# A change to a kernel

A Trainium2 kernel in raw Bass. Each change is traced through the code before it is run; then its result is given, and at the end why.

## The inputs

From the reference program:

~~~python
kernel_name = 'mk_hybrid_d1_jaxref_r8_3d8558'
~~~

The reference program's inputs, by name, type and shape:

~~~text
L0_attn_a_x: float32 [2, 2048, 128]
L0_attn_a_wq: float32 [1, 128, 128]
L0_attn_a_wk: float32 [1, 128, 128]
L0_attn_a_wv: float32 [1, 128, 128]
L0_attn_a_wo: float32 [1, 128, 128]
L0_attn_b_Wq: float32 [128, 1024]
L0_attn_b_Wk: float32 [128, 1024]
L0_attn_b_Wv: float32 [128, 1024]
L0_attn_b_Wf: float32 [128, 1024]
L0_attn_b_Wb: float32 [128, 16]
L0_attn_b_A_log: float32 [16]
L0_attn_b_dt_bias: float32 [1024]
L0_attn_b_Wg: float32 [128, 1024]
L0_attn_b_bg: float32 [1024]
L0_attn_b_Wo: float32 [1024, 128]
L0_attn_b_norm_w: float32 [64]
L0_ffn_W_r: float32 [128, 128]
L0_ffn_W_k: float32 [128, 128]
L0_ffn_W_v: float32 [128, 128]
L0_ffn_mu_r: float32 [128]
L0_ffn_mu_k: float32 [128]
~~~

## The kernel

This version passes the check below. Parts that the changes do not touch are left out, as marked.

~~~python
from contextlib import ExitStack
import numpy as np
import concourse.bass as bass
from concourse import mybir
F32 = mybir.dt.float32
F32R = mybir.dt.float32r
ALU = mybir.AluOpType
ACT = mybir.ActivationFunctionType
AX = mybir.AxisListType
P = 128
B, T, C = 2, 2048, 128
NT = T // P
GT = 4
G = GT * P
NG = T // G
H, D = 16, 64
HD = H * D
NP = H // 2
# ... lines 19 to 88 left out
def qkv_phase(nc, io, X, const, qk_hi, qk_lo, V):
    ctx = ExitStack()
    with ctx:
        sb = lambda name, shape, dt=F32: ctx.enter_context(nc.sbuf_tensor("qkv_" + name, shape, dt))
        sem = lambda name: ctx.enter_context(nc.semaphore("qkv_" + name))
        psum = lambda name: ctx.enter_context(nc.psum_tensor("qkv_" + name, [P, G], F32))
# ... lines 95 to 123 left out
        GROUPS = B * NG
# ... lines 125 to 128 left out
        def exists(g):
            return not isinstance(g.m, int) or 0 <= g.m < GROUPS
# ... lines 131 to 134 left out
        block = ctx.enter_context(nc.Block())
# ... lines 136 to 307 left out
def attention_phase(nc, io, X, const, qk_hi, qk_lo, V, w5_hi, w5_lo, ffn_weights, tables, next_norm):
    ctx = ExitStack()
    with ctx:
        sb = lambda name, shape, dt=F32: ctx.enter_context(nc.sbuf_tensor("at_" + name, shape, dt))
        sem = lambda name: ctx.enter_context(nc.semaphore("at_" + name))
# ... lines 313 to 315 left out
        PARTS = 10
        WIDTH = 5 * HD // (B * PARTS)
# ... lines 318 to 325 left out
        total = sb("total", [P, 2, 2])
        o_n = sb("o_n", [P, 2, P])
        oT = sb("oT", [P, 2, P])
        s_ps = ctx.enter_context(nc.psum_tensor("at_s_ps", [P, T], F32))
        t_ps = [ctx.enter_context(nc.psum_tensor(f"at_t_ps{k}", [P, G], F32)) for k in range(2)]
        o_ps = [ctx.enter_context(nc.psum_tensor(f"at_o_ps{k}", [P, G], F32)) for k in range(2)]
# ... lines 332 to 343 left out
        block = ctx.enter_context(nc.Block())
# ... lines 345 to 369 left out
        JOB = {job: k for k, job in enumerate(jobs)}
        def ring(b, job):
            k = JOB[job]
# ... lines 373 to 375 left out
        def copy_probs(eng, copy, b, n, j):
            k, before = ring(b, ("probs", n, j))
# ... lines 378 to 400 left out
        def _(eng):
# ... lines 402 to 411 left out
            def split_w5(b, k):
                eng.wait_ge(w5_loaded[k % 2], 16 * (b * (PARTS // 2) + k // 2 + 1))
                part = bass.ds((b * PARTS + k) * WIDTH, WIDTH)
                eng.tensor_copy(w5_hi[:, part], w5_raw[:, k % 2, :]).then_inc(w5_hi_done, 1)
                eng.wait_ge(w5_hi_done, b * PARTS + k + 1)
                eng.tensor_tensor(w5_lo[:, part], w5_raw[:, k % 2, :], w5_hi[:, part].bitcast(F32),
# ... lines 418 to 427 left out
        def _(eng):
# ... lines 429 to 445 left out
            def wait_bank(b, job):
                k, before = ring(b, job)
# ... lines 448 to 456 left out
            def values(b, n, j):
                N = b * NT + n
                k, before = ring(b, ("probs", n, j))
# ... lines 460 to 465 left out
                for t in range(min(GT, n + 1 - j * GT)):
# ... lines 467 to 471 left out
                    elif t == GT - 1:
# ... lines 473 to 477 left out
            def project_o(b, n):
                k, before = ring(b, ("oT", n, 0))
# ... lines 480 to 504 left out
        def _(eng):
# ... lines 506 to 521 left out
            def sum_rows(b, n):
                N = b * NT + n
                eng.wait_ge(exp_ready, b * BLK[NT] + BLK[n + 1] + CREDIT)
                eng.tensor_reduce(total[:, n % 2, 0:1], psums[:, n % 2, 0:blocks(n)], AX.X, ALU.add).then_inc(total_step, 1)
                eng.wait_ge(total_step, 2 * N + 1)
                eng.reciprocal(total[:, n % 2, 1:2], total[:, n % 2, 0:1]).then_inc(total_step, 1)
            def copy_oT(b, n):
                k, before = ring(b, ("oT", n, 0))
                eng.wait_ge(t_full[k], before + 1)
                eng.tensor_copy(oT[:, n % 2, :], t_ps[k][:, 0:P]).then_inc(t_read[k], 1)
            def residual(b, n):
                k, before = ring(b, ("wo", n, 0))
# ... lines 534 to 539 left out
            for b in range(B):
                maxima(b, 0)
                maxima(b, 1)
                for n in range(NT + 2):
# ... lines 544 to 556 left out
                    if b == B - 1 and n == NT - 2:
                        k, before = ring(b, ("wo", GT - 1, 0))
# ... lines 559 to 561 left out
        def _(eng):
            def exponentials(b, n):
                N = b * NT + n
                eng.wait_ge(ntop_step, 2 * N + 2)
                if n >= 2:
                    k, before = ring(b, ("probs", n - 2, blocks(n - 2) - 1))
# ... lines 568 to 574 left out
            def scale_o(b, n):
# ... lines 576 to 578 left out
                eng.activation(o_n[:, n % 2, :], o_ps[n % 2][:, 0:P], ACT.Copy, scale=total[:, n % 2, 1:2]).then_inc(o_ready, 1)
# ... lines 580 to 624 left out
def ffn_phase(nc, X, const, weights, norm, name, out=None, tables=None, next_norm=None):
    normed = 2
    wr, wk_hi, wk_lo, wv = weights.wr, weights.wk_hi, weights.wk_lo, weights.wv
    ctx = ExitStack()
    with ctx:
        sb = lambda what, shape, dt=F32: ctx.enter_context(nc.sbuf_tensor(name + what, shape, dt))
        sem = lambda what: ctx.enter_context(nc.semaphore(name + what))
        psum = lambda what: ctx.enter_context(nc.psum_tensor(name + what, [P, G], F32))
# ... lines 633 to 649 left out
        GROUPS = B * NG
# ... lines 651 to 654 left out
        def exists(g):
            return not isinstance(g.m, int) or 0 <= g.m < GROUPS
# ... lines 657 to 662 left out
        block = ctx.enter_context(nc.Block())
# ... lines 664 to 716 left out
        def _(eng):
# ... lines 718 to 734 left out
            def square(g):
# ... lines 736 to 739 left out
                eng.activation(k_act[:, g.b, :], k_pos[:, g.b, :], ACT.Square).then_inc(k_act_ready, 1)
            def slot(g):
# ... lines 742 to 746 left out
                if tables is not None and isinstance(g.m, int):
                    if g.m < 2:
                        tables.scalar_heads(eng, range(g.m * H // 2, (g.m + 1) * H // 2))
                    elif GROUPS - 2 <= g.m < GROUPS:
                        half = g.m - (GROUPS - 2)
                        tables.scalar_pairs(eng, range(half * NP // 2, (half + 1) * NP // 2))
                    elif g.m == GROUPS:
# ... lines 754 to 798 left out
PROJ = [("k", 0), ("k", 1), ("v", 0), ("v", 1), ("q", 0), ("q", 1), ("f", 0), ("f", 1), ("g", 0), ("g", 1)]
W = B * P
# ... lines 801 to 803 left out
def place_of(h):
    return (h % 2) * (NP // 2) + h // 4, slice((h // 2) % 2 * D, ((h // 2) % 2 + 1) * D)
def chunk(c):
    return slice(c * L, (c + 1) * L)
def w5_part(dst, w5, k):
    kind, half = PROJ[k // 2]
    if kind not in "fg":
        return dst, w5[:, k * HALF:(k + 1) * HALF]
    base, odd, part = PROJ.index((kind, 0)) * G, half, k % 2
    src = w5[:, base + part * G:base + (part + 1) * G].rearrange("c (j o d) -> c j o d", j=4, o=2)
    return dst.rearrange("c (j d) -> c j d", j=4), src[:, :, odd, :]
class Ring:
    def __init__(self, jobs, has, steps, banks):
        self.banks = banks
        self.place = {}
        had = [0] * banks
        for m in steps:
            for job in jobs:
                if has(m, job):
                    bank = len(self.place) % banks
                    self.place[m, job] = bank, had[bank]
                    had[bank] += 1
    def turn(self, m, job):
        return self.place[m, job]
class LinearTables:
    def __init__(self, io, const, sb, sem):
        self.io, self.const = io, const
        self.rate = sb("lt_rate", [P, H])
        self.rate_col = sb("lt_rate_col", [P, NP])
# ... lines 833 to 838 left out
    def make_room(self, nc, sb):
        with ExitStack() as whole:
            self.w_out = whole.enter_context(nc.sbuf_tensor("lt_w_out", [P, NP, P], F32))
        self.w_out_lo = sb("lt_w_out_lo", [P, NP, P], F32R)
        self.w_out_hi = sb("lt_w_out_hi", [P, NP, P], F32R)
        self.w_beta = sb("lt_w_beta", [P, H])
        self.norm_w = sb("lt_norm_w", [P, 1])
        self.bias_f = sb("lt_bias_f", [P, NP])
        self.bias_g = sb("lt_bias_g", [P, NP])
        self.decay = sb("lt_decay", [P, H, L])
        self.decay_q = sb("lt_decay_q", [P, NP, L])
        self.decay_k = sb("lt_decay_k", [P, H])
        self.decay_s = sb("lt_decay_s", [P, NP])
# ... lines 852 to 855 left out
        self.spread = sb("lt_spread", [P, NP, P], F32R)
        self.parts = sb("lt_parts", [P, B, P], F32R)
        self.state = sb("lt_state", [P, B, NP, D])
    def sync_rates(self, eng):
        src = self.io["a_log"].rearrange("(o n) -> o n", o=1).broadcast_to([P, H])
        eng.dma_start(self.rate[:, :], src).then_inc(self.rates_loaded, 16)
        for half in range(2):
            src = self.io["a_log_pairs"][half:half + 1, :].broadcast_to([D, NP])
            eng.dma_start(self.rate_col[half * D:(half + 1) * D, :], src).then_inc(self.rates_loaded, 16)
    LOADS = 15
    def sync(self, eng):
        io, loaded = self.io, self.loaded
        for half in range(2):
            rows = slice(half * D, (half + 1) * D)
            for odd in range(2):
                chunks = slice(odd * NP // 2, (odd + 1) * NP // 2)
                for row, where in (("dt_bias", self.bias_f), ("bg", self.bias_g)):
                    src = io[row].rearrange("(i h o d) -> d h o i", h=2, o=2, d=D)
                    eng.dma_start(where[rows, chunks], src[:, half, odd, :], allow_slow_non_contiguous=True).then_inc(loaded, 16)
                src = io["w_out"].rearrange("(i h o d) m -> d h o i m", h=2, o=2, d=D)
                eng.dma_start(self.w_out[rows, chunks, :], src[:, half, odd, :, :]).then_inc(loaded, 16)
# ... lines 877 to 879 left out
    def scalar_rates(self, eng):
# ... lines 881 to 883 left out
        for c in range(2):
            for where, at in ((self.lag, C_LAG), (self.strict, C_STRICT)):
                eng.activation(where[chunk(c), :], self.const[chunk(c), at + c * L:at + (c + 1) * L], ACT.Copy).then_inc(self.rate_step, 1)
# ... lines 887 to 898 left out
    def scalar_rest(self, eng):
        for c, left in enumerate((C_LAG + L, C_LEFT)):
            eng.activation(self.decay_k[chunk(c), :], self.rate[chunk(c), :], ACT.Exp,
                           scale=self.const[chunk(c), left:left + 1]).then_inc(self.decay_exp, 1)
# ... lines 903 to 915 left out
    def gpsimd_selectors(self, eng):
        eng.wait_ge(self.cleared, 7)
        for r in range(2):
            for low in range(2):
                rows = slice(low * D, (low + 1) * D)
# ... lines 921 to 934 left out
class LastFfn:
# ... lines 936 to 948 left out
    GROUPS = B * NG
# ... lines 950 to 1028 left out
    def square(self, eng, g):
# ... lines 1030 to 1034 left out
        eng.activation(self.k_act[:, g % 2, :], self.k_pos[:, g % 2, :], ACT.Square).then_inc(self.k_act_ready, 1)
    def clear(self, eng):
        eng.memset(self.xT[:, :, 0:1], 0.0).then_inc(self.set_up, 1)
    def low_part(self, eng, g):
        eng.wait_ge(self.hi_ready, g + 1)
        eng.tensor_tensor(self.x_lo[:, g % 2, :], self.xT[:, g % 2, :], self.x_hi[:, g % 2, :].bitcast(F32), ALU.subtract).then_inc(self.lo_ready, 1)
    def roots(self, eng, g):
        self.norm.inverse_roots(eng, Tile(0, g))
def linear_phase(nc, X, const, w5_hi, w5_lo, tables, norm, next_norm, weights, out):
    ctx = ExitStack()
    with ctx:
        sb = lambda what, shape, dt=F32: ctx.enter_context(nc.sbuf_tensor("la_" + what, shape, dt))
        sem = lambda what: ctx.enter_context(nc.semaphore("la_" + what))
        psum = lambda what: ctx.enter_context(nc.psum_tensor("la_" + what, [P, G], F32))
        w_beta, bias_f, bias_g = tables.w_beta, tables.bias_f, tables.bias_g
        decay, decay_q, decay_k, decay_s = tables.decay, tables.decay_q, tables.decay_k, tables.decay_s
        mhalf, ones, zeros, pick, spread = tables.mhalf, tables.ones, tables.zeros, tables.pick, tables.spread
        parts, state = tables.parts, tables.state
        ident = const[:, C_IDENT:C_IDENT + P]
        xn = norm.xn
        xT = sb("xT", [P, W])
        x_hi = sb("x_hi", [P, 2, W], F32R)
        x_lo = sb("x_lo", [P, 2, W], F32R)
        qT = sb("qT", [P, NP, W])
        f = sb("f", [P, NP, W])
        kT = sb("kT", [P, B, NP, P])
        qdT = sb("qdT", [P, B, NP, P])
        pT = sb("pT", [P, H, L])
        faded = sb("faded", [P, B, NP, D])
        u = sb("u", [P, NP, W])
# ... lines 1065 to 1070 stand in the diff
        ssk = sb("ssk", [P, B * H])
# ... lines 1072 to 1081 stand in the diff
        s_ps = [psum(f"s_ps{c}") for c in range(2)]
        full, read = bank_sems(sem, "full", BANKS), bank_sems(sem, "read", BANKS)
        names = ("xt_ready xlo_ready beta_ready qsq_ready ksq_ready usq_ready ksq_summed ssk_ready coef_step vb_ready kd_ready "
                 "qd_first qd_second faded_first faded_second o_full u_ready ug_ready scale_step attended recalled w_hi_ready w_lo_ready "
                 "uhi_ready ulo_ready").split()
        s = {n: sem(n) for n in names}
        up_full, up_read = bank_sems(sem, "up_full", 2), bank_sems(sem, "up_read", 2)
        k, v = [None, None], [None, None]
        with ExitStack() as keys_and_values:
            for odd in range(2):
                for where, what in ((k, "k"), (v, "v")):
                    where[odd] = keys_and_values.enter_context(nc.sbuf_tensor(f"la_{what}{odd}", [P, B, HD], F32))
        ffn = LastFfn(nc, X, const, weights, next_norm, out,
                      lambda what, shape, dt=F32: ctx.enter_context(nc.sbuf_tensor("f2_" + what, shape, dt)),
                      lambda what: ctx.enter_context(nc.semaphore("f2_" + what)),
                      {"xt": s_ps[1], "k": s_ps[0], "r": o_ps[0], "o": o_ps[1]})
        def exists(m):
            return 0 <= m < NT
        def has(m, job):
            if job == "xt":
                return exists(m + 2)
            if job in ("su", "sT", "sB", "y", "yt") or job[0] == "b" and job != "be":
                return exists(m - 1)
            if job in ("be", "s00", "s01") or job[0] in "kqv":
                return exists(m + 1)
# ... lines 1107 to 1113 stand in the diff
        def free(eng, m, job):
            bank, before = ring.turn(m, job)
            if before:
                eng.wait_ge(read[bank], before)
            return bank
        def written(eng, m, job):
            bank, before = ring.turn(m, job)
            eng.wait_ge(full[bank], before + 1)
            return bank
        def taken(eng, m, job):
            bank, before = ring.turn(m, job)
            eng.wait_ge(read[bank], before + 1)
        def tile(b):
            return slice(b * P, (b + 1) * P)
        def part(b, c):
            return slice(b * P + c * L, b * P + (c + 1) * L)
        def by_head(ap):
            return ap.rearrange("p (h d) -> p h d", d=D)
        def over_d(ap):
            return ap.unsqueeze(2).broadcast_to([P, H, D])
        def two(bank):
            return ps[bank][:, :].rearrange("p (r t) -> p r t", r=2)
        def four(where):
            return where[:, :].rearrange("p (r t) -> p r t", r=4)
        def decay_queries(eng, m, b):
            taken(eng, m - 1, "q3")
            if m > 0:
                eng.wait_ge(s["o_full"], B * (m - 1) + b + 1)
            by_chunk = lambda ap: ap.rearrange("p r (c t) -> p r c t", c=2)
            eng.tensor_tensor(by_chunk(qdT[:, b, :, :]), by_chunk(qT[:, :, tile(b)]),
                              decay_q[:, :, :].unsqueeze(2).broadcast_to([P, NP, 2, L]), ALU.mult).then_inc(s["qd_second" if b else "qd_first"], 1)
        block = ctx.enter_context(nc.Block())
        @block.tensor
        def _(eng):
# ... lines 1148 to 1153 left out
            def betas(n):
                bank = free(eng, n - 1, "be")
# ... lines 1156 to 1164 left out
            def by_token(m, job):
                n, b, half = m + 1, int(job[1]) // 2, int(job[1]) % 2
                if job == "k0":
                    eng.wait_ge(s["xlo_ready"], n + 1)
                bank = free(eng, m, job)
                at = (AT_K if job[0] == "k" else AT_V) + half * G
                three(ps[bank][:, :], (x_hi[:, n % 2, tile(b)], x_lo[:, n % 2, tile(b)]),
                      (w5_hi[:, at:at + G], w5_lo[:, at:at + G])).then_inc(full[bank], 1)
            def by_feature(m, job):
                n = m + 1 if job[0] == "q" else m
                bank = free(eng, m, job)
                for r in range(2):
                    at = {"q": AT_Q, "f": AT_F, "g": AT_G}[job[0]] + (2 * int(job[1]) + r) * P
                    mm = three(ps[bank][:, r * W:(r + 1) * W], (w5_hi[:, at:at + P], w5_lo[:, at:at + P]),
                               (x_hi[:, n % 2, :], x_lo[:, n % 2, :]))
                mm.then_inc(full[bank], 1)
            def turn_k(m, b):
                for half in range(2):
                    taken(eng, m, f"k{2 * b + half}")
                banks = [free(eng, m, f"kT{2 * b + c}") for c in range(2)]
                for r in range(NP):
                    for c, bank in enumerate(banks):
                        mm = eng.transpose(ps[bank][:, r * L:(r + 1) * L], k[(m + 1) % 2][chunk(c), b, r * P:(r + 1) * P], ident[chunk(c), chunk(c)])
                        if r == NP - 1:
                            mm.then_inc(full[bank], 1)
            def scores(m, b):
                for job in ("kT2", "kT3") if b else ("kT0", "kT1", "q3"):
                    taken(eng, m - 1, job)
                at = scored(m, b)
                banks = [free(eng, at, f"s{b}{odd}") for odd in range(2)]
                for r in range(NP):
                    for c in range(2):
                        for odd, bank in enumerate(banks):
                            rows = slice(odd * D, (odd + 1) * D)
                            mm = eng.matmul(ps[bank][chunk(c), r * L:(r + 1) * L], kT[rows, b, r, chunk(c)], qT[rows, r, part(b, c)],
                                            start=True, stop=True)
                            if r == NP - 1 and c == 1:
                                mm.then_inc(full[bank], 1)
            def attend(m, b, turn):
                if turn == 0:
# ... lines 1205 to 1207 left out
                    for odd in range(2):
                        taken(eng, scored(m, b), f"s{b}{odd}")
                else:
                    eng.wait_ge(s["attended"], 2 * (B * m + b) + 1)
                for i in range(4):
                    for h in (4 * i, 4 * i + 1, 4 * i + 2, 4 * i + 3):
                        rows, own = place_of(h)[1], (turn + h) % 2
                        mm = eng.matmul(o_ps[h % 2][rows, part(i, own)], v[m % 2][chunk(own), b, h * D:(h + 1) * D], pT[chunk(own), h, :],
                                        start=(i == 0 and turn == 0), stop=False, skip_group_check=True)
                mm.then_inc(s["attended"], 1)
            def recall(m, b, c):
                if c == 0:
                    eng.wait_ge(s["attended"], 2 * (B * m + b + 1))
                    eng.wait_ge(s["qd_second" if b else "qd_first"], m + 1)
                    if m > 0:
                        eng.wait_ge(up_read[1], B * (m - 1) + b + 1)
                else:
                    eng.wait_ge(up_read[0], B * m + b + 1)
                for i in range(4):
                    for h in (4 * i, 4 * i + 3, 4 * i + 2, 4 * i + 1):
                        rows, own = place_of(h)[1], slice(h % 2 * D, (h % 2 + 1) * D)
                        mm = eng.matmul(o_ps[h % 2][rows, part(i, c)], state[own, b, h // 2, :], qdT[own, b, h // 2, chunk(c)],
                                        start=False, stop=True, skip_group_check=True)
                mm.then_inc(s["o_full" if c else "recalled"], 1)
            def update(*which):
                for m, b, c in which:
                    eng.wait_ge(s["kd_ready"], B * m + b + 1)
                    eng.wait_ge(s["vb_ready"], B * m + b + 1)
                    if m > 0 or b > 0:
                        eng.wait_ge(up_read[c], B * m + b)
                for h in range(H):
                    rows, cols = slice((h % 2) * D, (h % 2 + 1) * D), slice(h * D, (h + 1) * D)
                    for m, b, c in which:
                        mm = eng.matmul(s_ps[c][rows, (h // 2) * D:(h // 2 + 1) * D], k[m % 2][chunk(c), b, cols], v[m % 2][chunk(c), b, cols],
                                        start=True, stop=True)
                        if h == H - 1:
                            mm.then_inc(up_full[c], 1)
            def sum_squares(m, job):
                bank = free(eng, m, job)
# ... lines 1247 to 1260 stand in the diff
                bank = free(eng, m, "sT")
                for b in range(B):
                    mm = eng.transpose(ps[bank][:, tile(b)], total[:, tile(b)], ident)
                mm.then_inc(full[bank], 1)
            def turn_scales(m):
                eng.wait_ge(s["scale_step"], 3 * m)
                bank = free(eng, m, "sB")
                for b in range(B):
                    mm = eng.transpose(ps[bank][:, tile(b)], parts[:, b, :].bitcast(F32), ident)
                mm.then_inc(full[bank], 1)
            def spread_scales(m, j):
                if j == 0:
                    taken(eng, m, "sB")
                bank = free(eng, m, f"b{j}")
                for r in range(2):
                    mm = eng.matmul(ps[bank][:, r * W:(r + 1) * W], spread[:, 2 * j + r, :], scT[:, :], start=True, stop=True)
                mm.then_inc(full[bank], 1)
            def project_out(m):
                if m == 1:
                    eng.wait_ge(s["w_lo_ready"], 1)
                eng.wait_ge(s["ulo_ready"], 4 * m)
                bank = free(eng, m, "y")
                out = ps[bank][:, 0:W]
                for c in range(NP):
                    eng.matmul(out, tables.w_out_hi[:, c, :], u_hi[:, c, :], start=(c == 0), stop=False)
                    eng.matmul(out, tables.w_out_hi[:, c, :], u_lo[:, c, :], start=False, stop=False)
                    mm = eng.matmul(out, tables.w_out_lo[:, c, :], u_hi[:, c, :], start=False, stop=(c == NP - 1))
                mm.then_inc(full[bank], 1)
            def turn_y(m):
                taken(eng, m, "y")
                bank = free(eng, m, "yt")
                for b in range(B):
                    mm = eng.transpose(ps[bank][:, tile(b)], yT[:, tile(b)], ident)
                mm.then_inc(full[bank], 1)
            def step(m):
                prv, now, nxt = exists(m - 1), exists(m), exists(m + 1)
                if now:
                    by_feature(m, "f0")
                    by_feature(m, "f1")
# ... lines 1300 to 1305 stand in the diff
                if now:
                    by_feature(m, "f3")
                if nxt:
                    betas(m + 1)
                    by_token(m, "k0")
                    by_token(m, "k1")
                    by_token(m, "v0")
                    by_token(m, "v1")
                if now:
                    attend(m, 0, 0)
                if nxt:
                    turn_k(m, 0)
                if now:
                    attend(m, 0, 1)
                    scores(m, 1)
                    recall(m, 0, 0)
                if nxt:
                    by_token(m, "k2")
                    by_token(m, "k3")
# ... lines 1325 to 1331 stand in the diff
                elif now:
# ... lines 1333 to 1345 stand in the diff
                if prv:
                    project_out(m)
                if now:
                    by_feature(m, "g0")
                    by_feature(m, "g1")
                if prv:
                    turn_y(m)
                if now:
                    by_feature(m, "g2")
                    attend(m, 1, 0)
                if nxt:
                    turn_k(m, 1)
                if now:
                    attend(m, 1, 1)
                if nxt:
                    scores(m + 1, 0)
                if now:
                    recall(m, 1, 0)
                    by_feature(m, "g3")
                if exists(m + 2):
                    turn_x(m + 2)
                if m == LAST:
                    ffn.turn(eng, 1)
                if now:
                    recall(m, 1, 1)
                if now and nxt:
                    update((m, 1, 1), (m + 1, 0, 0))
# ... lines 1373 to 1376 left out
            sum_squares(NT, "su")
# ... lines 1378 to 1387 left out
                spread_scales(NT, j)
            ffn.keys(eng, 2)
            ffn.receptance(eng, 2)
            project_out(NT)
            ffn.values(eng, 1)
            ffn.values(eng, 2)
            turn_y(NT)
            ffn.receptance(eng, 3)
            ffn.keys(eng, 3)
            ffn.turn(eng, 4)
            ffn.values(eng, 3)
            for g in range(4, ffn.GROUPS):
                if g + 1 < ffn.GROUPS:
                    ffn.turn(eng, g + 1)
                ffn.receptance(eng, g)
                if g > 4:
                    ffn.values(eng, g - 1)
                ffn.keys(eng, g)
            ffn.values(eng, ffn.GROUPS - 1)
        @block.vector
        def _(eng):
            def decayed(m, b):
                if m > 0 or b > 0:
                    eng.wait_ge(s["attended"], 2 * (B * m + b))
                for odd in range(2):
                    bank = written(eng, scored(m, b), f"s{b}{odd}")
                    eng.tensor_tensor(pT[:, odd::2, :], ps[bank][:, :].rearrange("p (r t) -> p r t", r=NP), decay[:, odd::2, :],
                                      ALU.mult).then_inc(read[bank], 1)
            def guard_q(m):
                bank = written(eng, m, "sq")
                eng.tensor_scalar(ssq[:, :], ps[bank][:, 0:W], L2_EPS ** 2, 256 * RMS_EPS, ALU.max, ALU.mult).then_inc(read[bank], 1)
            def add_totals(m):
                taken(eng, m - 1, "sq")
                bank = written(eng, m, "su")
                eng.tensor_tensor(total[:, :], ps[bank][:, 0:W], ssq[:, :], ALU.add).then_inc(read[bank], 1)
            def gather_totals(m):
                bank = written(eng, m, "sT")
                rows = ps[bank][:, 0:W].rearrange("p (q r) -> p q r", r=32)
                eng.tensor_copy(scale[:, :, :].rearrange("p b (j r) -> p (b j) r", r=4), rows[:, :, 0:4]).then_inc(read[bank], 1)
            def scale_u(m, j):
                eng.wait_ge(s["ug_ready"], B * m)
                bank = written(eng, m, f"b{j}")
                part = u[:, 2 * j:2 * j + 2, :]
                eng.tensor_tensor(part, two(bank), part, ALU.mult).then_inc(read[bank], 1)
            def low_u(m, j):
                eng.wait_ge(s["uhi_ready"], 4 * (m - 1) + j + 1)
                part = slice(2 * j, 2 * j + 2)
                eng.tensor_tensor(u_lo[:, part, :], u[:, part, :], u_hi[:, part, :].bitcast(F32), ALU.subtract).then_inc(s["ulo_ready"], 1)
            def sum_k(n, b):
                eng.wait_ge(s["ksq_ready"], B * n + b + 1)
                if b == 0 and n > 0:
                    eng.wait_ge(s["coef_step"], 3 * n)
                eng.tensor_reduce(ssk[:, b * H:(b + 1) * H], by_head(sq_k), AX.X, ALU.add).then_inc(s["ksq_summed"], 1)
            def guard_k(n):
                eng.wait_ge(s["ksq_summed"], B * (n + 1))
                eng.tensor_scalar(ssk[:, :], ssk[:, :], L2_EPS ** 2, 4.0, ALU.max, ALU.mult).then_inc(s["ssk_ready"], 1)
            def gate_o(m, b):
                eng.wait_ge(s["o_full"], B * m + b + 1)
                taken(eng, m, "f3")
                if b == 0 and m > 0:
                    eng.wait_ge(s["ulo_ready"], 4 * m)
                for odd in range(2):
                    part = slice(odd * NP // 2, (odd + 1) * NP // 2)
                    eng.scalar_tensor_tensor(u[:, part, tile(b)], f[:, part, tile(b)], 1.0, four(o_ps[odd]),
                                             ALU.add, ALU.mult).then_inc(s["u_ready"], 1)
            def gate_u(m, b):
                taken(eng, m, "g3")
# ... lines 1455 to 1457 left out
            def new_state(m, b, c):
                eng.wait_ge(up_full[c], B * m + b + 1)
                if c == 0:
                    eng.wait_ge(s["recalled"], B * m + b + 1)
                eng.wait_ge(s["faded_second" if c else "faded_first"], B * m + b + 1)
                eng.tensor_tensor(state[:, b, :, :], s_ps[c][:, :].rearrange("p (r e) -> p r e", r=NP), faded[:, b, :, :],
                                  ALU.add).then_inc(up_read[c], 1)
            def residual(m):
                bank = written(eng, m, "yt")
                xs = X[:, :, :].rearrange("p (b t) c -> p b t c", b=B)[:, :, m - 1:m, :]
                ys = ps[bank][:, 0:W].rearrange("p (b t c) -> p b t c", b=B, t=1)
                eng.tensor_tensor(xs, ys, xs, ALU.add).then_inc(read[bank], 1)
            def normalize(n):
                written(eng, n - 4, "xt")
                norm.normalize(eng, Tile(0, n))
            def split_w_out():
                eng.wait_ge(s["w_hi_ready"], 1)
                eng.tensor_tensor(tables.w_out_lo[:, :, :], tables.w_out[:, :, :], tables.w_out_hi[:, :, :].bitcast(F32),
                                  ALU.subtract).then_inc(s["w_lo_ready"], 1)
            def split_w_out():
                eng.wait_ge(s["w_hi_ready"], 1)
                eng.tensor_tensor(tables.w_out_lo[:, :, :], tables.w_out[:, :, :], tables.w_out_hi[:, :, :].bitcast(F32),
                                  ALU.subtract).then_inc(s["w_lo_ready"], 1)
            def step(m):
                prv, now, nxt = exists(m - 1), exists(m), exists(m + 1)
                if prv and now:
# ... lines 1484 to 1489 stand in the diff
                if now:
                    decay_queries(eng, m, 1)
                if now and exists(m + 2):
                    normalize(m + 2)
                if m == LAST:
                    ffn.moments(eng, 2)
                    ffn.moments(eng, 3)
# ... lines 1497 to 1503 stand in the diff
                    new_state(m, 0, 1)
                if prv:
                    for j in range(4):
                        scale_u(m, j)
                    for j in range(4):
                        low_u(m, j)
                if nxt:
                    sum_k(m + 1, 1)
                    guard_k(m + 1)
                if m == LAST - 1:
                    ffn.normalize(eng, 0)
                    ffn.normalize(eng, 1)
                if now:
                    gate_o(m, 0)
                if m >= -1 and exists(m + 3):
                    norm.moments(eng, Tile(0, m + 3))
                if m == LAST - 2:
                    ffn.moments(eng, 0)
                    ffn.moments(eng, 1)
                if prv:
                    residual(m)
                if m == LAST:
                    ffn.normalize(eng, 2)
                if now:
                    new_state(m, 1, 0)
                if nxt:
                    decayed(m + 1, 0)
                if now:
# ... lines 1532 to 1545 left out
                low_u(NT, j)
            ffn.moments(eng, 4)
            ffn.output(eng, 1)
            ffn.normalize(eng, 4)
            ffn.moments(eng, 5)
            residual(NT)
            ffn.normalize(eng, 5)
            taken(eng, NT, "yt")
            ffn.moments(eng, 6)
            ffn.output(eng, 2)
            ffn.output(eng, 3)
            ffn.normalize(eng, 6)
            ffn.moments(eng, 7)
            ffn.output(eng, 4)
            ffn.normalize(eng, 7)
            for g in range(5, ffn.GROUPS):
                ffn.output(eng, g)
        @block.scalar
        def _(eng):
            def silu_token(m, job):
                n, b, half = m + 1, int(job[1]) // 2, int(job[1]) % 2
                if exists(m - 1):
                    eng.wait_ge(up_full[1], B * (m - 1) + b + 1)
                bank = written(eng, m, job)
                where = k if job[0] == "k" else v
                eng.activation(where[n % 2][:, b, half * G:(half + 1) * G], ps[bank][:, :], ACT.Silu).then_inc(read[bank], 1)
            def silu_q(m, j):
# ... lines 1573 to 1579 stand in the diff
                where, bias = (f, bias_f) if kind == "f" else (gate, bias_g)
                if j == 0 and m > 0:
                    if kind == "f":
                        eng.wait_ge(s["u_ready"], 2 * B * m)
                    else:
                        eng.wait_ge(s["ug_ready"], B * m)
                        written(eng, m, "y")
                bank = written(eng, m, f"{kind}{j}")
                for r in range(2):
                    c = 2 * j + r
                    act = eng.activation(where[:, c, :], ps[bank][:, r * W:(r + 1) * W], ACT.Tanh, bias=bias[:, c:c + 1], scale=0.5)
# ... lines 1591 to 1598 stand in the diff
                eng.wait_ge(tables.w_ready, 1)
                eng.activation(tables.w_out_hi[:, :, :], tables.w_out[:, :, :], ACT.Copy).then_inc(s["w_hi_ready"], 1)
            def copy_kT(m, j):
                b, c = j // 2, j % 2
                bank = written(eng, m, f"kT{j}")
                eng.activation(kT[:, b, :, chunk(c)], ps[bank][:, :].rearrange("p (r t) -> p r t", r=NP), ACT.Copy).then_inc(read[bank], 1)
            def copy_scales(m):
                bank = written(eng, m, "sB")
                eng.activation(scT[:, :], ps[bank][:, 0:W], ACT.Copy).then_inc(read[bank], 1)
            def copy_y(m):
                bank = written(eng, m, "y")
                eng.activation(yT[:, :], ps[bank][:, 0:W], ACT.Copy).then_inc(read[bank], 1)
            def copy_x(n):
                if n > 0:
                    eng.wait_ge(s["xlo_ready"], n)
                    written(eng, n - 2, "be")
                bank = written(eng, n - 2, "xt")
                eng.activation(xT[:, :], ps[bank][:, 0:W], ACT.Copy).then_inc(s["xt_ready"], 1)
                eng.activation(x_hi[:, n % 2, :], ps[bank][:, 0:W], ACT.Copy).then_inc(read[bank], 1)
            def beta_tanh(n):
                if n > 0:
                    eng.wait_ge(s["coef_step"], 3 * n)
                bank = written(eng, n - 1, "be")
                eng.activation(beta[:, :], ps[bank][:, 0:B * H], ACT.Tanh, scale=0.5).then_inc(read[bank], 1)
            def square_k(n, b):
                taken(eng, n - 1, f"k{2 * b + 1}")
# ... lines 1625 to 1641 stand in the diff
                if prv:
                    square_u(m - 1, 1)
                if now:
                    for j in range(4):
                        gates(m, "f", j)
                if nxt:
# ... lines 1648 to 1662 stand in the diff
                    square_k(m + 1, 0)
# ... lines 1664 to 1682 stand in the diff
                    ffn.copy_x(eng, 0)
                if prv:
                    copy_y(m)
                if now:
                    square_u(m, 0)
                    for j in range(3):
                        gates(m, "g", j)
                if nxt:
                    copy_kT(m, 2)
                    copy_kT(m, 3)
                if now:
                    gates(m, "g", 3)
                if exists(m + 2):
                    copy_x(m + 2)
                if m == LAST:
                    ffn.copy_x(eng, 1)
            for m in STEPS[:-1]:
                step(m)
            square_u(LAST, 1)
            ffn.square(eng, 0)
            ffn.copy_x(eng, 2)
            ffn.tanh(eng, 0)
            ffn.square(eng, 1)
            ffn.tanh(eng, 1)
            ffn.copy_x(eng, 3)
            copy_scales(NT)
            for j in range(4):
# ... lines 1710 to 1722 left out
        def _(eng):
            def low_x(n):
                eng.wait_ge(s["xt_ready"], n + 1)
                taken(eng, n - 2, "xt")
                if n > 1:
                    written(eng, n - 2, "g3")
                eng.tensor_tensor(x_lo[:, n % 2, :], xT[:, :], x_hi[:, n % 2, :].bitcast(F32), ALU.subtract).then_inc(s["xlo_ready"], 1)
            def coefficients(n):
                taken(eng, n - 1, "be")
# ... lines 1732 to 1738 left out
            def weigh_v(n, b):
                eng.wait_ge(s["coef_step"], 3 * (n + 1))
                taken(eng, n - 1, f"v{2 * b}")
                taken(eng, n - 1, f"v{2 * b + 1}")
                own = by_head(v[n % 2][:, b, :])
                eng.tensor_tensor(own, own, over_d(coef[:, b * H:(b + 1) * H]), ALU.mult).then_inc(s["vb_ready"], 1)
            def decay_keys(n, b):
                eng.wait_ge(s["ksq_ready"], B * n + b + 1)
                for half in range(2):
                    written(eng, n - 1, f"kT{2 * b + half}")
                own = by_head(k[n % 2][:, b, :])
                eng.tensor_tensor(own, own, over_d(decay_k[:, :]), ALU.mult).then_inc(s["kd_ready"], 1)
            def fade(m, b, c):
                if c > 0:
                    eng.wait_ge(up_read[0], B * m + b + 1)
                elif m > 0:
                    eng.wait_ge(up_read[1], B * (m - 1) + b + 1)
                over_e = decay_s[:, :].unsqueeze(2).broadcast_to([P, NP, D])
                eng.tensor_tensor(faded[:, b, :, :], state[:, b, :, :], over_e, ALU.mult).then_inc(s["faded_second" if c else "faded_first"], 1)
            def invert_totals(m):
                taken(eng, m, "sT")
# ... lines 1760 to 1766 left out
            def step(m):
                prv, now, nxt = exists(m - 1), exists(m), exists(m + 1)
                if now:
                    decay_queries(eng, m, 0)
                if now and exists(m + 2):
# ... lines 1772 to 1774 left out
                if prv:
                    invert_totals(m)
                if now and nxt:
                    decay_keys(m, 1)
                if now and nxt:
                    fade(m, 0, 1)
                if now:
# ... lines 1782 to 1785 left out
                if nxt:
# ... lines 1787 to 1791 left out
                if now and nxt:
# ... lines 1793 to 1820 left out
def build(nc, io, out):
    ctx = ExitStack()
    with ctx:
        sb = lambda name, shape, dt=F32: ctx.enter_context(nc.sbuf_tensor(name, shape, dt))
# ... lines 1825 to 1828 left out
        sem = lambda name: ctx.enter_context(nc.semaphore(name))
# ... lines 1830 to 1832 left out
        with ExitStack() as attention:
            qk_hi = attention.enter_context(nc.sbuf_tensor("qk_hi", [P, 2 * B * T], F32R))
            qk_lo = attention.enter_context(nc.sbuf_tensor("qk_lo", [P, 2 * B * T], F32R))
            V = attention.enter_context(nc.sbuf_tensor("V", [P, B * NT, C], F32))
# ... lines 1837 to 1843 left out
def constants():
# ... lines 1845 to 1853 left out
    half = C // 2
    freqs = np.power(np.float32(ROTARY_BASE), -np.arange(half, dtype=np.float32) / np.float32(half)).astype(np.float32)
# ... lines 1856 to 1858 left out
def kernel(**inputs):
# ... lines 1860 to 1867 left out
    arrays = {
# ... lines 1869 to 1876 left out
        "w5": np.concatenate([big[kind][:, half * G:(half + 1) * G] for kind, half in PROJ], axis=1),
# ... lines 1878 to 1881 left out
        "a_log_pairs": a["L0_attn_b_A_log"].reshape(NP, 2).T,
# ... lines 1883 to 1892 left out
~~~

## The check

Each version is built for the chip and then run in the instruction-level simulator with its race detector on. The run must end, and the outputs must be finite and agree with the reference within bounds. A version can fail by a data race, a semaphore race, a deadlock, NaN or inf, wrong values, a read of memory that it has not written, or a refusal by the build. The simulator fills memory that was never written with NaN and refuses most reads of bytes that still belong to an earlier tile. The race detector takes semaphore waits and drains, with what follows from them, as order. Queue order serves between TensorE's matmuls and transposes, except in the row-tile case below; on another engine it does not order a compute instruction's write after an earlier compute instruction's read, whatever the distance. It also counts as data races, when nothing orders them, two engines on one PSUM bank and 32-partition quadrant, reads included; two matmuls from different row tiles of one tiling mode into one bank and quadrant; and two Pool instructions in which different Q7 cores both read or both write the same 16 partitions, the cores being counted from each operand's start partition. A wait on an engine's compute instruction covers its earlier compute instructions. Most reads of SBUF or PSUM bytes last written under another tensor's name are refused, padding included.

## Change 1, to the kernel above

~~~diff
--- before.py
+++ after.py
@@ -1065,6 +1065,7 @@
         with ExitStack() as before_scaling:
             sq = before_scaling.enter_context(nc.sbuf_tensor("la_sq", [P, NP, W], F32))
             gate = before_scaling.enter_context(nc.sbuf_tensor("la_gate", [P, NP, W], F32))
+        sq_q = sb("sq_q", [P, NP, W])
         u_hi = sb("u_hi", [P, NP, W], F32R)
         u_lo = sb("u_lo", [P, NP, W], F32R)
         sq_k = next_norm.xn[:, :, :].rearrange("p b g -> p (b g)")
@@ -1072,10 +1073,12 @@
         beta = sb("beta", [P, B * H])
         coef = sb("coef", [P, B * H])
         ssq = sb("ssq", [P, W])
-        total = sb("total", [P, W])
+        with ExitStack() as before_scales:
+            total = before_scales.enter_context(nc.sbuf_tensor("la_total", [P, W], F32))
+        with ExitStack() as before_output:
+            scT = before_output.enter_context(nc.sbuf_tensor("la_scT", [P, W], F32R))
+        yT = sb("yT", [P, W])
         scale = sb("scale", [P, B, H])
-        scT = sb("scT", [P, W], F32R)
-        yT = sb("yT", [P, W])
         BANKS = 4
         ps = [psum(f"ps{r}") for r in range(BANKS)]
         o_ps = [psum(f"o_ps{r}") for r in range(2)]
@@ -1107,7 +1110,7 @@
             return exists(m)
         STEPS = range(-2, NT + 1)
         LAST = NT - 1
-        ring = Ring(("f0 f1 su f2 sT f3 be k0 k1 v0 v1 kT0 kT1 s10 s11 k2 k3 sq sB b0 b1 b2 b3 v2 v3 q0 q1 q2 q3 y g0 g1 yt g2 "
+        ring = Ring(("f0 f1 su sq f2 sT f3 be k0 k1 v0 v1 kT0 kT1 s10 s11 k2 k3 sB v2 b0 b1 b2 b3 v3 q0 q1 q2 q3 y g0 g1 yt g2 "
                      "kT2 kT3 s00 s01 g3 xt").split(), has, STEPS, BANKS)
         def scored(m, b):
             return m - 1 if b == 0 else m
@@ -1247,14 +1250,14 @@
                 if job == "sq":
                     if m == 0:
                         eng.wait_ge(tables.ones_set, 10)
-                    eng.wait_ge(s["qsq_ready"], 2 * (m + 1))
+                    eng.wait_ge(s["qsq_ready"], m + 1)
                 else:
                     eng.wait_ge(s["usq_ready"], B * m)
                 for r in range(2):
                     for quad in range(4):
                         chunk = 2 * quad + r if job == "sq" else 4 * r + quad
                         mm = eng.matmul(ps[bank][32 * quad:32 * (quad + 1), 0:W], pick[:, r if job == "sq" else 2 + r, :],
-                                        sq[:, chunk, :], start=(r == 0), stop=(r == 1))
+                                        (sq_q if job == "sq" else sq)[:, chunk, :], start=(r == 0), stop=(r == 1))
                 mm.then_inc(full[bank], 1)
             def turn_totals(m):
                 taken(eng, m, "su")
@@ -1300,6 +1303,7 @@
                 if prv:
                     sum_squares(m, "su")
                 if now:
+                    sum_squares(m, "sq")
                     by_feature(m, "f2")
                 if prv:
                     turn_totals(m)
@@ -1325,7 +1329,6 @@
                 if m == 0:
                     update((m, 0, 0))
                 if now:
-                    sum_squares(m, "sq")
                     recall(m, 0, 1)
                 if now and nxt:
                     update((m, 0, 1), (m, 1, 0))
@@ -1333,13 +1336,15 @@
                     update((m, 1, 0))
                 if prv:
                     turn_scales(m)
+                if nxt:
+                    by_token(m, "v2")
+                if prv:
                     for j in range(4):
                         spread_scales(m, j)
                 if m == LAST:
                     eng.wait_ge(up_read[1], B * LAST)
                     ffn.turn(eng, 0)
                 if nxt:
-                    by_token(m, "v2")
                     by_token(m, "v3")
                     for j in range(4):
                         by_feature(m, f"q{j}")
@@ -1484,6 +1489,9 @@
                     new_state(m - 1, 1, 1)
                 if prv:
                     add_totals(m)
+                if now:
+                    guard_q(m)
+                if prv:
                     gather_totals(m)
                     gate_u(m - 1, 0)
                     gate_u(m - 1, 1)
@@ -1497,7 +1505,6 @@
                 if now:
                     decayed(m, 1)
                     new_state(m, 0, 0)
-                    guard_q(m)
                 if nxt:
                     sum_k(m + 1, 0)
                 if now and nxt:
@@ -1573,7 +1580,7 @@
                 if j == 0 and exists(m):
                     eng.wait_ge(s["qd_first"], m + 1)
                     eng.wait_ge(s["qd_second"], m + 1)
-                    eng.wait_ge(s["qsq_ready"], 2 * (m + 1))
+                    eng.wait_ge(s["qsq_ready"], m + 1)
                 bank = written(eng, m, f"q{j}")
                 eng.activation(qT[:, 2 * j:2 * j + 2, :], two(bank), ACT.Silu).then_inc(read[bank], 1)
             def gates(m, kind, j):
@@ -1591,8 +1598,6 @@
                 act.then_inc(read[bank], 1)
             def high_u(m, j):
                 taken(eng, m, f"b{j}")
-                if j == 0 and exists(m):
-                    written(eng, m, "sq")
                 part = slice(2 * j, 2 * j + 2)
                 eng.activation(u_hi[:, part, :], u[:, part, :], ACT.Copy).then_inc(s["uhi_ready"], 1)
             def high_w_out():
@@ -1625,17 +1630,14 @@
                 if n > 0 or b > 0:
                     eng.wait_ge(s["ksq_summed"], B * n + b)
                 eng.activation(sq_k, k[n % 2][:, b, :], ACT.Square).then_inc(s["ksq_ready"], 1)
-            def square_q(m, half):
-                if half == 0 and m > 0:
-                    written(eng, m, "su")
-                part = slice(half * NP // 2, (half + 1) * NP // 2)
-                eng.activation(sq[:, part, :], qT[:, part, :], ACT.Square).then_inc(s["qsq_ready"], 1)
+            def square_q(n):
+                if n > 0:
+                    written(eng, n - 1, "sq")
+                eng.activation(sq_q[:, :, :], qT[:, :, :], ACT.Square).then_inc(s["qsq_ready"], 1)
             def square_u(m, b):
                 eng.wait_ge(s["u_ready"], 2 * (B * m + b + 1))
                 if b == 0 and m > 0:
                     written(eng, m, "y")
-                elif b == 0:
-                    written(eng, m, "sq")
                 eng.activation(sq[:, :, tile(b)], u[:, :, tile(b)], ACT.Square).then_inc(s["usq_ready"], 1)
             def step(m):
                 prv, now, nxt = exists(m - 1), exists(m), exists(m + 1)
@@ -1648,15 +1650,11 @@
                     beta_tanh(m + 1)
                     silu_token(m, "k0")
                     silu_token(m, "k1")
-                if now:
-                    square_q(m, 0)
                 if nxt:
                     silu_token(m, "v0")
                     silu_token(m, "v1")
                     copy_kT(m, 0)
                     copy_kT(m, 1)
-                if now:
-                    square_q(m, 1)
                 if nxt:
                     silu_token(m, "k2")
                     silu_token(m, "k3")
@@ -1664,19 +1662,18 @@
                 if prv:
                     copy_scales(m)
                 if nxt:
+                    silu_token(m, "v2")
                     square_k(m + 1, 1)
                 if prv:
                     high_u(m, 0)
                     high_u(m, 1)
-                if nxt:
-                    silu_token(m, "v2")
-                if prv:
                     high_u(m, 2)
                     high_u(m, 3)
                 if nxt:
                     silu_token(m, "v3")
                     for j in range(4):
                         silu_q(m, j)
+                    square_q(m + 1)
                 if m == -1:
                     high_w_out()
                 if m == LAST:
~~~

### Trace

1. Hunks in order.
 - Hunk 1: `sq_q = sb("sq_q", [P, NP, W])` is added after the closed stack `before_scaling` and before `u_hi`; it is 8·256·4 = 8192 bytes per partition.
 - Hunk 2: `total` and `scT` each move into a stack closed at once; `yT` follows them, then `scale`.
 - Hunk 3: ring order puts `sq` after `su`, and `v2` after `sB`.
 - Hunk 4: `sum_squares` waits for `qsq_ready` at m+1 and reads `sq_q` for job `sq`.
 - Hunks 5 to 7: PE issues `sq` before `f2`, and `v2` before the b jobs.
 - Hunks 8 and 9: Vector issues `guard_q(m)` right after `add_totals(m)`.
 - Hunk 10: the `silu_q` wait becomes m+1.
 - Hunk 11: `high_u` loses `written(sq)`.
 - Hunk 12: `square_q(n)` writes `sq_q` in one instruction after waiting for `sq` of n-1; `square_u` loses its b == 0, m == 0 wait.
 - Hunks 13 and 14: Scalar issues `square_q(m + 1)` after `silu_q`, and `v2` before `square_k(m + 1, 1)`.

2. Ring against issue order. With all jobs present a step has 40 of them: f0 1, f1 2, su 3, sq 4, f2 5, sT 6, f3 7, be 8, ... k3 18, sB 19, v2 20, b0 21 to b3 24, v3 25, ... g3 39, xt 40. PE issues `su`, `sq`, `f2`, then `turn_totals`, and later `turn_scales`, `v2`, b0 to b3, `v3`. This is the ring's order, so counts per bank agree. Four banks divide 40, so `sq` follows the previous step's `xt` in its bank.

3. Does the new order deadlock? b3 (24) needs v2 (20) read, and Scalar reads v2 before `high_u`. v3 (25) needs b0 (21) read, and Vector's `scale_u` does that. `sq(m)` needs `xt` of m-1 read by `copy_x(m + 1)` at the end of Scalar's step m-1. No cycle appears. `square_q(0)` runs in step -1 with no wait for an older sum, and `square_q(1)` waits for the `sq(0)` sum that PE issues early in step 0. The chain moves.

4. The `total`, `scT`, `yT` overlay. Each has 256·4 = 1024 bytes, so a closed stack hands the same bytes on. In step m, `total` is written by `add_totals`, read by PE in `turn_totals`; `scT` is written after `written(eng, m, "sB")`, a later PE instruction. `yT` is written after `written(eng, m, "y")`, behind the four `spread_scales` reads of `scT`. The next `add_totals(m + 1)` waits on `su(m + 1)`, which PE issues after `turn_y(m)`, and a wait on a PE instruction covers earlier ones. Each name is rewritten in full before its own read. This overlay holds.

5. Vector neighbours `add_totals(m)` and `guard_q(m)`. The first reads `ssq[:, :]`, the second writes it. Is there a wait between them that proves the read finished? `guard_q` waits only for `written(eng, m, "sq")`. That matmul waits for `qsq_ready` at m+1 (a Scalar instruction of step m-1) and for the read of `xt` of m-1 on Scalar. PE's `taken(eng, m, "su")`, which does cover `add_totals`, comes afterwards in `turn_totals`. Formerly `gather_totals` waited on `sT` between the two and closed this. Queue order on Vector does not order a write after an earlier read, so from m = 1 on this is an unordered write after read. At m = 0 there is no `add_totals`.

6. What bytes does `sq_q` get? `sq` and `gate` are allocated in `with ExitStack() as before_scaling:` and released when it closes. Before the change the next two allocations, `u_hi` and `u_lo`, each of 8192 bytes, took the places of `sq` and `gate`. The old waits confirm this: `high_u` waited for the `sq` sum before writing `u_hi`, `square_u` waits for `y`, the reader of `u_hi`, before writing `sq`, and `gates` for g waits for `y` before writing `gate`. Now `sq_q` is the first allocation after the release. It takes the bytes of `sq`; `u_hi` moves onto `gate`, and `u_lo` takes new space.

7. `u_hi` on `gate`: `gates` for g in step m waits for `y(m)`, which has read `u_hi`. `high_u(m)` in step m follows `taken(b0)`, which is behind Vector's `gate_u(m - 1)` through `ug_ready`. That pair remains ordered.

8. `sq_q` on `sq`, run by hand.
 - Step -1, Scalar: `square_q(0)` writes the bytes as `sq_q`.
 - Step 0, PE: `sum_squares(0, "sq")` reads `sq_q`; the bytes are still its own. `su` does not exist at m = 0.
 - Step 0, Scalar: after `silu_q`, `square_q(1)` waits for `sq(0)` and writes `sq_q`. Later in the same step `square_u(0, 0)` writes `sq[:, :, tile(0)]`, over half of those bytes.
 - Step 1, Scalar: `square_u(0, 1)` writes `sq[:, :, tile(1)]`, over the other half.
 - Step 1, PE: `su(1)` waits `usq_ready` at 2, so both writes have landed; it reads `sq` correctly. Next `sum_squares(1, "sq")` reads `sq_q[:, chunk, :]`, whose bytes were last written as `sq`.
 No line rewrites `sq_q` in between: `square_q(2)` comes only later in Scalar's step 1. The read is under a foreign name on every schedule, and without that refusal it would sum squares of u in place of q.

9. Which comes first? `guard_q(1)` of step 5 waits for `full` of the `sq(1)` matmul, so the refused read of step 8 precedes the write of the `ssq` race.

10. Build side. Growth is about 8192 bytes less 2048, and the total cannot be formed from the printed lines. The new matmul operand is fp32 in SBUF with the same shape as `sq`, as before. Nothing printed points to a refusal.

11. Weighing. Two faults stand: the overlay of `sq_q` on `sq`, certain at step 1's `sum_squares(1, "sq")`, and the unordered rewrite of `ssq`, which comes just after. The forecast is a refused read of bytes last written under another tensor's name.

Verdict before the run: it reads memory that it has not written, or goes out of bounds (chance of passing: 3 in 100).

### Result

The version failed with a data race.

~~~text
RaceCondition: Single-core race (core 0)
READ(la_qT) without proper synchronization with prior op WRITE(la_qT) which is Activation instruction #337, but this READ is only synchronized with Activation instructions through #336.
Prior Instruction I-14592 : ACT Activation wait:S[la_full0]>=4 out=[dt.float32@la_qT_set:[[2048, 128], [1, 512]]] in=[dt.float32@la_ps0_set:[[512, 128], [1, 512]], 0, 1, 0] func=ActivationFunctionType.Silu  update:S[la_read0]++1
Current Instruction I-14599 : ACT Activation out=[dt.float32@la_sq_q_set:[[2048, 128], [1, 2048]]] in=[dt.float32@la_qT_set:[[2048, 128], [1, 2048]], 0, 1, 0] func=ActivationFunctionType.Square  update:S[la_qsq_ready]++1
~~~

## Trying a fix

The message is Scalar against itself: I-14599, `square_q`, reads all of `qT`, while I-14592, Activation #337, wrote part of it; only #336 is covered. `full0` at 4 identifies q0 of step -1: bank 0 has had `xt`, `v0` and `k2` before it, at places 0, 4, 8 and then 12. Hunk 14 set `square_q(m + 1)` right behind the four `silu_q`, and at n = 0 it waits for nothing. For n > 0, `sq` of n-1 is older than these writes too. A repair must prove that the q3 write is done, which covers q0 to q2, so the wait belongs in `square_q`. The same slip, trusting queue order, stands in `guard_q` (step 5): it rewrites `ssq` with no wait on `add_totals`. Step 8's overlay also remains: `sq_q` must leave the bytes of `sq`.

~~~diff
--- before.py
+++ after.py
@@ -1066,7 +1066,7 @@
             sq = before_scaling.enter_context(nc.sbuf_tensor("la_sq", [P, NP, W], F32))
             gate = before_scaling.enter_context(nc.sbuf_tensor("la_gate", [P, NP, W], F32))
-        sq_q = sb("sq_q", [P, NP, W])
         u_hi = sb("u_hi", [P, NP, W], F32R)
         u_lo = sb("u_lo", [P, NP, W], F32R)
+        sq_q = sb("sq_q", [P, NP, W])
         sq_k = next_norm.xn[:, :, :].rearrange("p b g -> p (b g)")
         ssk = sb("ssk", [P, B * H])
@@ -1420,4 +1420,6 @@
                                       ALU.mult).then_inc(read[bank], 1)
             def guard_q(m):
+                if m > 0:
+                    taken(eng, m, "su")
                 bank = written(eng, m, "sq")
                 eng.tensor_scalar(ssq[:, :], ps[bank][:, 0:W], L2_EPS ** 2, 256 * RMS_EPS, ALU.max, ALU.mult).then_inc(read[bank], 1)
@@ -1632,4 +1634,5 @@
                 eng.activation(sq_k, k[n % 2][:, b, :], ACT.Square).then_inc(s["ksq_ready"], 1)
             def square_q(n):
+                taken(eng, n - 1, "q3")
                 if n > 0:
                     written(eng, n - 1, "sq")
~~~

`read` of q3's bank rises when the last `silu_q` ends, so the wait covers all of `qT` and cannot block. `su` of the same step is read by the instruction just before `guard_q`, so that wait ends too. With `sq_q` after `u_lo`, `u_hi` and `u_lo` regain the bytes of `sq` and `gate`, under the waits on `y` and the b jobs; the total stays that of the version already built. The left-out lines, which may hide a relied-on wait, are the remaining risk. Chance of passing: 87 in 100.

The patched version passed the check.

The pass confirms the three edits together; the patched version was not run on a chip. The wait in `square_q` cures the reported race and gives up only the start of the squares before the last `silu_q` has ended. Neither the wait in `guard_q` nor the move of `sq_q` was tested alone, so neither is proven needed by a run. The early squares, the new ring order and the small overlay all stay.

## Why change 1 failed

The deciding rule comes from the message: queue order on ScalarE does not count as completion of an earlier write.

Before the change, PE's `scores` took `q3` and then issued `f0`, and Scalar's `gates` waited for `f0` before `square_q(m, 0)`. That chain covered every write to `qT`.

Harm on a chip is unclear. The Trainium skill's VectorE page measures stale same-engine reads, one ScalarE case among them (an accumulator output used as `scale`), but this streaming read starts 1536 elements before the part written by `q3`.

The trace in hindsight. Step 3 fell short, though what it says of deadlock is true. It said that "`square_q(0)` runs in step -1 with no wait for an older sum" and "The chain moves". It asked only about deadlock and did not ask whether `qT` was complete. The printed `silu_q` output `qT[:, 2 * j:2 * j + 2, :]`, the loop before `square_q(m + 1)`, and the absence of a `read` wait would have shown the race. The moved block also lost the `f0` wait that used to stand before it.

Step 9 orders its two faults correctly, but neither comes first: the race is in step -1, before step 1's sum. Step 11 fell short in counting only two faults and in forecasting the refused read.

The other two faults were not reached by the failing run, but both are likely real. The patched version has neither: it allocates `sq_q` after `u_lo`, so `u_hi` and `u_lo` take the places of `sq` and `gate` again, and `guard_q` gains `taken(eng, m, "su")` for m > 0. The ring count of 40 in step 2 is right.

To carry over. When a same-engine consumer is moved closer to its producer, look for a wait between the two that proves the producer has finished: on its own completion increment, or on one that is ordered after it. Find which wait covered it before the move.
